# A change to a kernel

A Trainium2 kernel in raw Bass. Each change is traced through the code before it is run; then its result is given, and at the end why.

## The inputs

From the reference program:

~~~python
kernel_name = 'mk_xattn_ffn_d1_seqx_r4_d9d9d3'
~~~

The reference program's inputs, by name, type and shape:

~~~text
x: float32 [16, 256, 512]
ctx_2048: float32 [16, 256, 512]
L0_ffn_gate_up_packed: int32 [2816, 64]
L0_ffn_gate_up_scales: float16 [4, 2816]
L0_ffn_down_packed: int32 [512, 176]
L0_ffn_down_scales: float16 [11, 512]
~~~

## The kernel

This version passes the check below. Parts that the changes do not touch are left out, as marked.

~~~python
import concourse.bass as bass
from concourse import mybir
from contextlib import ExitStack
F32 = mybir.dt.float32
F32R = mybir.dt.float32r
F16 = mybir.dt.float16
U32 = mybir.dt.uint32
ALU = mybir.AluOpType
ACT = mybir.ActivationFunctionType
AXIS_X = mybir.AxisListType.X
P = 128
ROWS_PER_BATCH = 256
J = ROWS_PER_BATCH // P
RT = 2 * J
LN_EPS = 1e-5
RMS_EPS = 1e-6
PE_WHEN = {
    (1, 5): [("scores", 0, 0)], (2, 1): [("scores", 0, 1)], (2, 5): [("scores", 0, 2)], (3, 1): [("scores", 0, 3)],
    (3, 6): [("turn_ctx", 0, 0)], (3, 7): [("turn_ctx", 0, 1)],
    (4, 5): [("mix", 0, 0, 0)], (4, 6): [("mix", 0, 0, 1)], (4, 7): [("mix", 0, 0, 2)], (5, 0): [("mix", 0, 0, 3)],
    (5, 2): [("mix", 0, 1, 0)], (5, 4): [("mix", 0, 1, 1)], (5, 6): [("mix", 0, 1, 2)], (5, 7): [("mix", 0, 1, 3)],
    (6, 1): [("scores", 1, 0)], (6, 5): [("scores", 1, 1)], (7, 1): [("scores", 1, 2)], (7, 5): [("scores", 1, 3)],
# ... lines 23 to 26 left out
DVE_WHEN = {
# ... lines 28 to 36 left out
ACT_WHEN = {
# ... lines 38 to 42 left out
POOL_WHEN = {
# ... lines 44 to 46 left out
    (6, 5): [("exp_lo", 1, 0), ("rstd2", 0)], (7, 1): [("exp_lo", 1, 1)], (7, 5): [("exp_lo", 1, 2)], (8, 1): [("exp_lo", 1, 3)],
    (10, 2): [("rstd2", 1)],
}
def xattn_ffn_kernel(nc, x, ctx_in, gu_packed, gu_scales, dn_packed, dn_scales, out):
    B, S, D = x.shape
    I = dn_scales.shape[0] * P
    G = D // P
    T = I // P
    WG = P // 8
    MACROS = B // 2
    MACRO_ROWS = RT * P
# ... lines 58 to 60 left out
    GROUP_SUMS = T * 2 * G
    HALF_SUMS = GROUP_SUMS // 2
    GU_CHUNKS = [(0, 4), (4, 8), (8, 11)]
    DN_CHUNKS = [(0, 4), (4, 8), (8, 11)]
    CHUNK_USES = [2 * t0 for t0, _ in GU_CHUNKS] + [2 * T + g0 for g0, _ in DN_CHUNKS]
    CHUNK_WORDS = 2 * 4 * D // 8
    es = ExitStack()
    with es:
        def sb(name, shape, dt):
            return es.enter_context(nc.sbuf_tensor(name, shape, dt))
        def sem(name):
            return es.enter_context(nc.semaphore(name))
# ... lines 73 to 79 left out
        minus_half = sb("minus_half", [P, RT], F32)
        x_sb = [sb(f"x_sb{b}", [P, J, D], F32) for b in range(2)]
        ctx_sb = [sb(f"ctx_sb{b}", [P, J, D], F32) for b in range(2)]
        xn_hi = sb("xn_hi", [P, J, D], F32R)
        xn_lo = sb("xn_lo", [P, J, D], F32R)
        ctx_hi = sb("ctx_hi", [P, J, D], F32R)
        ctx_lo = sb("ctx_lo", [P, J, D], F32R)
        work = sb("work", [P, 2, D], F32)
        exp_hi = sb("exp_hi", [P, G, D], F32R)
        exp_lo = sb("exp_lo", [P, G, D], F32R)
        ctxT_hi = sb("ctxT_hi", [P, G, ROWS_PER_BATCH], F32R)
        ctxT_lo = sb("ctxT_lo", [P, G, ROWS_PER_BATCH], F32R)
        x2_new = sb("x2_new", [P, RT, D], F32)
        xT_hi = sb("xT_hi", [P, G, MACRO_ROWS], F32R)
        xT_lo = sb("xT_lo", [P, G, MACRO_ROWS], F32R)
        bn = sb("bn", [P, 2, J, 6], F32)
        mv1 = sb("mv1", [P, J, 2], F32)
        mv2 = sb("mv2", [P, RT, 2], F32)
        var1 = sb("var1", [P, J], F32)
        var2 = sb("var2", [P, RT], F32)
        rstd1 = sb("rstd1", [P, J], F32)
        rstd2 = sb("rstd2", [P, RT], F32)
        neg_max = sb("neg_max", [P, G], F32)
        exp_sum = sb("exp_sum", [P, G], F32)
# ... lines 104 to 107 left out
        with ExitStack() as scratch:
            def tmp(name, shape, dt):
                return scratch.enter_context(nc.sbuf_tensor(name, shape, dt))
# ... lines 111 to 120 left out
        part_b = sb("part_b", [P, 2, MACRO_ROWS], F32)
# ... lines 122 to 124 left out
        HBUF = 2
        h_hi = sb("h_hi", [P, HBUF, MACRO_ROWS], F32R)
        h_lo = sb("h_lo", [P, HBUF, MACRO_ROWS], F32R)
        x2_cur = sb("x2_cur", [P, RT, D], F32)
        square = sb("square", [P, D], F16)
        psD = [es.enter_context(nc.psum_tensor(f"psD{i}", [P, D], F32)) for i in range(RT)]
        psG = [es.enter_context(nc.psum_tensor(f"psG{i}", [P, D], F32)) for i in range(2)]
        psA = [es.enter_context(nc.psum_tensor(f"psA{i}", [P, D], F32)) for i in range(2)]
        turn_banks = [psG[0], psG[1], psA[0], psA[1]]
        x_in = [sem(f"x_in{b}") for b in range(2)]
        ctx_loaded = [sem(f"ctx_loaded{b}") for b in range(2)]
        gu_words_in = sem("gu_words_in")
        dn_words_in = sem("dn_words_in")
# ... lines 138 to 143 left out
        bits_masked = sem("bits_masked")
        decoded = sem("decoded")
# ... lines 146 to 151 left out
        ln1_stats = sem("ln1_stats")
        ln1_aggr = sem("ln1_aggr")
        ln1_var = sem("ln1_var")
        rstd1_done = sem("rstd1_done")
# ... lines 156 to 171 left out
        ln2_stats = sem("ln2_stats")
        ln2_aggr = sem("ln2_aggr")
        ln2_var = sem("ln2_var")
# ... lines 175 to 180 left out
        even_scaled = sem("even_scaled")
        odd_scaled = sem("odd_scaled")
# ... lines 183 to 194 left out
        def wait(eng, semaphore, count):
            if not isinstance(count, int) or count > 0:
                eng.wait_ge(semaphore, count)
        def is_first(m):
            return isinstance(m, int) and m == 0
        def gu_chunk(c):
            t0, t1 = GU_CHUNKS[c]
            words = gu_words[:, :, :].rearrange("p (k t) w -> p k (t w)", k=2)
            return words[:, :, t0 * 64:t1 * 64], 2, (t1 - t0) * 64
        def dn_chunk(c):
            g0, g1 = DN_CHUNKS[c]
            return dn_words[:, :, g0 * WG:g1 * WG], G, (g1 - g0) * WG
        def down_users(m, t):
            before = t - HBUF if t >= HBUF else max(u for u in range(T) if u % HBUF == t % HBUF) - T
            return m * (T * RT) + (before + 1) * RT
        @block.sync
        def _(sp):
            def load_x(a, b):
                sp.dma_start(x_sb[b][:, :, :],
                             x_rows[bass.ds(a * MACRO_ROWS + b * ROWS_PER_BATCH, ROWS_PER_BATCH), :]
                             .rearrange("(j p) d -> p j d", p=P)).then_inc(x_in[b], 16)
# ... lines 216 to 259 left out
        def _(pe):
            def three_passes(bank, stationary, moving, first, last):
                (s_hi, s_lo), (m_hi, m_lo) = stationary, moving
                nc.tensor.matmul(bank, s_hi, m_hi, start=first, stop=False)
                nc.tensor.matmul(bank, s_lo, m_hi, start=False, stop=False)
                return nc.tensor.matmul(bank, s_hi, m_lo, start=False, stop=last)
            def scores(a, b, e):
                q = a * 2 + b
                wait(pe, xn_lo_done, q * J + J)
                wait(pe, ctx_lo_done, q * J + J)
                if e < 2:
                    if b == 0:
                        wait(pe, xT_lo_done, a * G)
                    else:
                        wait(pe, x2_done, q * J)
                else:
                    wait(pe, exp_done, q * G + e - 1)
                for j in range(J):
                    last = three_passes(psA[e % 2][:, :],
                                        (ctx_hi[:, j, e * P:(e + 1) * P], ctx_lo[:, j, e * P:(e + 1) * P]),
                                        (xn_hi[:, j, :], xn_lo[:, j, :]), j == 0, j == J - 1)
                last.then_inc(scores_done, 1)
            def turn_ctx(a, b, pair):
                q = a * 2 + b
                wait(pe, exp_done, q * G + 3 + pair)
                for k in range(2):
                    for j in range(J):
                        e = 2 * pair + k
                        last = nc.tensor.transpose(psA[pair][:, (k * J + j) * P:(k * J + j + 1) * P],
                                                   ctx_sb[b][:, j, e * P:(e + 1) * P], ident32[:, :])
                last.then_inc(ctx_turned, 1)
            def mix(a, b, j, e):
                q = a * 2 + b
                if e == 0:
                    wait(pe, ctxT_lo_done, q * G + G)
                    wait(pe, exp_lo_done, q * G + G)
                last = three_passes(psA[j][:, :],
                                    (ctxT_hi[:, e, j * P:(j + 1) * P], ctxT_lo[:, e, j * P:(j + 1) * P]),
                                    (exp_hi[:, e, :], exp_lo[:, e, :]), e == 0, e == G - 1)
                if e == G - 1:
                    last.then_inc(mix_done, 1)
            def turn_xn2(a):
                wait(pe, xn2_done, a * RT + RT)
                wait(pe, even_scaled, a * HALF_SUMS)
                wait(pe, odd_scaled, a * HALF_SUMS)
                for k in range(G):
                    for rt in range(RT):
                        last = nc.tensor.transpose(turn_banks[k][:, rt * P:(rt + 1) * P],
                                                   ctx_sb[rt // J][:, rt % J, k * P:(k + 1) * P], ident32[:, :])
                    last.then_inc(xn2_turned, 1)
# ... lines 310 to 320 left out
            def down(m, t, rt):
                if rt == 0:
                    wait(pe, h_lo_done, m * T + t + 1)
                if t == 0:
                    wait(pe, final_done, m * RT - RT + rt + 1)
                if is_first(m) and t == 0 and rt == 0:
                    wait(pe, down_lo_done, T)
                cols = slice(rt * P, (rt + 1) * P)
                three_passes(psD[rt][:, :], (h_hi[:, t % HBUF, cols], h_lo[:, t % HBUF, cols]),
                             (down_hi[:, t, :], down_lo[:, t, :]), t == 0, t == T - 1).then_inc(down_done, 1)
            def turn_weights(c):
                wait(pe, reordered, c + 1)
                if c < len(GU_CHUNKS):
                    t0, t1 = GU_CHUNKS[c]
                    for i in range(2 * (t1 - t0)):
                        use = 2 * t0 + i
                        wait(pe, gu_copied, use - RT + 1)
                        for g in range(G):
                            last = nc.tensor.matmul(psD[use % RT][:, g * P:(g + 1) * P],
                                                    values[:, i * D + g * P:i * D + (g + 1) * P], ident16[:, :],
                                                    start=True, stop=True)
                        last.then_inc(weights_turned, 1)
                else:
                    g0, g1 = DN_CHUNKS[c - len(GU_CHUNKS)]
                    wait(pe, diag_made, c - len(GU_CHUNKS) + 1)
                    for g in range(g0, g1):
                        use = 2 * T + g
                        if use - RT < 2 * T:
                            wait(pe, gu_copied, use - RT + 1)
                        else:
                            wait(pe, down_lo_done, g - RT + 1)
                        for o in range(G):
                            at = (o * (g1 - g0) + g - g0) * P
                            last = nc.tensor.matmul(psD[use % RT][:, o * P:(o + 1) * P], values[:, at:at + P],
                                                    diag[:, o, g - g0, :], start=True, stop=True)
                        last.then_inc(weights_turned, 1)
            STEPS = {"scores": scores, "turn_ctx": turn_ctx, "mix": mix}
            def ffn(m, attend):
                for t in range(T):
                    for n in range(2 * G):
                        group_sum(m, t, n)
                        if t == 0 and n % 2 and not is_first(m):
                            down(m - 1, T - 2, n // 2)
                        if t == 1 and n < RT and not is_first(m):
                            down(m - 1, T - 1, n)
                        if t == 2 and n >= RT:
                            down(m, 0, n - RT)
                        if t > 2 and n % 2:
                            down(m, t - 2, n // 2)
                        if attend:
                            for name, *what in PE_WHEN.get((t, n), []):
                                STEPS[name](m + 1, *what)
                if attend:
                    turn_xn2(m + 1)
# ... lines 375 to 378 left out
            for o in range(G):
                last = nc.tensor.matmul(psD[1][:, o * T:(o + 1) * T], dn_scale_rows[:, o * P:(o + 1) * P],
                                        ident16[0:T, 0:T], start=True, stop=True)
            last.then_inc(scales_turned, 1)
            for e in range(G):
                scores(0, 0, e)
            wait(pe, scales_ready, 2)
            turn_weights(0)
            for pair in range(2):
                turn_ctx(0, 0, pair)
            for j in range(J):
                for e in range(G):
                    mix(0, 0, j, e)
            turn_weights(1)
            for e in range(G):
                scores(0, 1, e)
            turn_weights(2)
            for pair in range(2):
                turn_ctx(0, 1, pair)
            for j in range(J):
                for e in range(G):
                    mix(0, 1, j, e)
            turn_weights(3)
            turn_xn2(0)
            turn_weights(4)
            turn_weights(5)
            ffn(0, True)
            with pe.Fori(1, MACROS - 1) as m:
                ffn(m, True)
            ffn(MACROS - 1, False)
            for t in (T - 2, T - 1):
                for rt in range(RT):
                    down(MACROS - 1, t, rt)
        @block.vector
        def _(dve):
            def layer_norm_stats(src, mean_var, var, half, names, q, scale):
                stats_sem, aggr_sem, var_sem = names
                for j in range(J):
                    nc.vector.bn_stats(bn[:, half, j, :], src(j)).then_inc(stats_sem, 1)
                wait(dve, stats_sem, q * J + J)
                nc.vector.memset(var, 0.0)
                for j in range(J):
                    nc.vector.bn_aggr(mean_var[:, j, :], bn[:, half, j, :]).then_inc(aggr_sem, 1)
                wait(dve, aggr_sem, q * J + J)
                nc.vector.tensor_scalar(var, mean_var[:, :, 1], LN_EPS, scale, ALU.add, ALU.mult).then_inc(var_sem, 1)
            def ln1(a, b):
                wait(dve, x_in[b], a * 16 + 16)
                layer_norm_stats(lambda j: x_sb[b][:, j, :], mv1[:, :, :], var1[:, :], 0,
                                 (ln1_stats, ln1_aggr, ln1_var), a * 2 + b, float(D))
            def normalise1(a, b):
                q = a * 2 + b
                wait(dve, rstd1_done, q + 1)
                wait(dve, exp_lo_done, q * G)
                for j in range(J):
                    nc.vector.tensor_scalar(work[:, j, :], x_sb[b][:, j, :], mv1[:, j, 0:1], rstd1[:, j:j + 1],
                                            ALU.subtract, ALU.mult).then_inc(xn_done, 1)
            def maximum(a, b, e):
                q = a * 2 + b
                wait(dve, scores_done, q * G + e + 1)
                nc.vector.tensor_reduce(neg_max[:, e:e + 1], psA[e % 2][:, :], AXIS_X, ALU.max,
                                        negate=True).then_inc(max_done, 1)
            def inverse_sums(a, b):
                q = a * 2 + b
                wait(dve, exp_done, q * G + G)
                nc.vector.reciprocal(inv_sum[:, :], exp_sum[:, :]).then_inc(inv_sum_done, 1)
            def split_ctxT(a, b, pair):
                q = a * 2 + b
                wait(dve, ctx_turned, q * 2 + pair + 1)
                if pair == 0:
                    wait(dve, inv_sum_done, q + 1)
                    wait(dve, mix_done, q * J)
                for k in range(2):
                    e = 2 * pair + k
                    nc.vector.tensor_scalar(ctxT_hi[:, e, :], psA[pair][:, k * 256:(k + 1) * 256],
                                            inv_sum[:, e:e + 1], None, ALU.mult).then_inc(ctxT_hi_done, 1)
                for k in range(2):
                    e = 2 * pair + k
                    wait(dve, ctxT_hi_done, q * G + e + 1)
                    nc.vector.scalar_tensor_tensor(out=ctxT_lo[:, e, :], in0=psA[pair][:, k * 256:(k + 1) * 256],
                                                   scalar=inv_sum[:, e:e + 1], in1=ctxT_hi[:, e, :].bitcast(F32),
                                                   op0=ALU.mult, op1=ALU.subtract).then_inc(ctxT_lo_done, 1)
            def residual(a, b, j):
                q = a * 2 + b
                wait(dve, mix_done, q * J + j + 1)
                wait(dve, x2_copied, a * 16)
                nc.vector.tensor_tensor(x2_new[:, J * b + j, :], psA[j][:, :], x_sb[b][:, j, :],
                                        ALU.add).then_inc(x2_done, 1)
            def ln2(a, b):
                q = a * 2 + b
                wait(dve, x2_done, q * J + J)
                layer_norm_stats(lambda j: x2_new[:, J * b + j, :], mv2[:, J * b:J * b + J, :],
                                 var2[:, J * b:J * b + J], 1, (ln2_stats, ln2_aggr, ln2_var), q, 1.0)
            def normalise2(a, b):
                q = a * 2 + b
                wait(dve, rstd2_done, q + 1)
                for j in range(J):
                    rt = J * b + j
                    nc.vector.tensor_scalar(ctx_sb[b][:, j, :], x2_new[:, rt, :], mv2[:, rt, 0:1],
                                            rstd2[:, rt:rt + 1], ALU.subtract, ALU.mult).then_inc(xn2_done, 1)
            def split_xT(a):
                for k in range(G):
                    wait(dve, xT_hi_done, a * G + k + 1)
                    nc.vector.tensor_tensor(xT_lo[:, k, :], turn_banks[k][:, :], xT_hi[:, k, :].bitcast(F32),
                                            ALU.subtract).then_inc(xT_lo_done, 1)
# ... lines 483 to 503 left out
            def finish(m, rt):
                wait(dve, inv_rms_done, m + 1)
                wait(dve, x2_copied, m * 16 + 16)
                nc.vector.scalar_tensor_tensor(out=x2_cur[:, rt, :], in0=psD[rt][:, :], scalar=inv_rms[:, rt:rt + 1],
                                               in1=x2_cur[:, rt, :], op0=ALU.mult, op1=ALU.add).then_inc(final_done, 1)
            def decode(c):
                words, a, n = gu_chunk(c) if c < len(GU_CHUNKS) else dn_chunk(c - len(GU_CHUNKS))
                wait(dve, gu_words_in if c < len(GU_CHUNKS) else dn_words_in, 16)
                wait(dve, reordered, c)
                def view(t):
                    return t[:, 0:a * n].rearrange("p (a n) -> p a n", a=a)
                for i in range(4):
                    wait(dve, decoded, 4 * c + i)
                    nc.vector.tensor_scalar(view(sign_bits), words, 12 - 4 * i, 0x80008000,
                                            ALU.logical_shift_left, ALU.bitwise_and).then_inc(bits_masked, 1)
                    shift = ALU.logical_shift_left if i < 3 else ALU.logical_shift_right
                    nc.vector.tensor_scalar(view(value_bits), words, abs(9 - 4 * i), 0x0E000E00,
                                            shift, ALU.bitwise_and).then_inc(bits_masked, 1)
                    wait(dve, bits_masked, 2 * (4 * c + i) + 2)
                    nc.vector.tensor_tensor(planes[:, i, 0:a * n], sign_bits[:, 0:a * n], value_bits[:, 0:a * n],
                                            ALU.bitwise_or).then_inc(decoded, 1)
            def down_rest(c):
                for g in range(*DN_CHUNKS[c]):
                    use = 2 * T + g
                    wait(dve, down_hi_done, g + 1)
                    nc.vector.scalar_tensor_tensor(out=down_lo[:, g, :], in0=psD[use % RT][:, :], scalar=16384.0,
                                                   in1=down_hi[:, g, :].bitcast(F32), op0=ALU.mult,
                                                   op1=ALU.subtract).then_inc(down_lo_done, 1)
            STEPS = {"ln1": ln1, "normalise1": normalise1, "maximum": maximum, "inverse_sums": inverse_sums,
                     "split_ctxT": split_ctxT, "residual": residual, "ln2": ln2, "normalise2": normalise2}
            def ffn(m, attend):
                first = is_first(m)
                for t in range(T):
                    for n in range(1, 2 * G, 2):
                        scale_odd(m, t, n)
                        if n == 1 and t > 0:
                            times_up(m, t - 1)
                        if n == 1 and t == 0 and not first:
                            times_up(m - 1, T - 1)
                        if n == 7:
                            silu(m, t)
                        if not first:
                            if (t, n) == (1, 7):
                                mean_squares(m - 1)
                            if (t, n) == (2, 1):
                                finish(m - 1, 0)
                                finish(m - 1, 1)
                            if (t, n) == (2, 3):
                                finish(m - 1, 2)
                                finish(m - 1, 3)
                        if attend:
                            for name, *what in DVE_WHEN.get((t, n), []):
                                STEPS[name](m + 1, *what)
                if attend:
                    split_xT(m + 1)
            ln1(0, 0)
            normalise1(0, 0)
            wait(dve, scales_turned, 1)
            turned = psD[0][:, 0:G * 2 * T].rearrange("p (g k t) -> p g k t", g=G, k=2)
            for k in range(2):
                last = nc.vector.tensor_scalar(gu_scale[:, :, k, :], turned[:, :, k, :], 0.5 if k else 1.0, None, ALU.mult)
# ... lines 565 to 568 left out
            decode(0)
            for e in range(G):
                maximum(0, 0, e)
            decode(1)
            inverse_sums(0, 0)
            for pair in range(2):
                split_ctxT(0, 0, pair)
            for j in range(J):
                residual(0, 0, j)
            ln2(0, 0)
            ln1(0, 1)
            normalise2(0, 0)
            normalise1(0, 1)
            decode(2)
            for e in range(G):
                maximum(0, 1, e)
            decode(3)
            inverse_sums(0, 1)
            for pair in range(2):
                split_ctxT(0, 1, pair)
            for j in range(J):
                residual(0, 1, j)
            ln2(0, 1)
            normalise2(0, 1)
            down_rest(0)
            split_xT(0)
            decode(4)
            down_rest(1)
            decode(5)
            down_rest(2)
            ffn(0, True)
            with dve.Fori(1, MACROS - 1) as m:
                ffn(m, True)
# ... lines 602 to 607 left out
        def _(act):
            def xn_high(a, b):
                q = a * 2 + b
                wait(act, scores_done, q * G)
                for j in range(J):
                    wait(act, xn_done, q * J + j + 1)
                    nc.scalar.activation(xn_hi[:, j, :], work[:, j, :], ACT.Copy).then_inc(xn_hi_done, 1)
            def ctx_high(a, b):
                q = a * 2 + b
                wait(act, ctx_loaded[b], a * 16 + 16)
                wait(act, scores_done, q * G)
                for j in range(J):
                    nc.scalar.activation(ctx_hi[:, j, :], ctx_sb[b][:, j, :], ACT.Copy).then_inc(ctx_hi_done, 1)
            def exponent(a, b, e):
                q = a * 2 + b
                wait(act, max_done, q * G + e + 1)
                wait(act, inv_sum_done, q)
                if e < 2:
                    wait(act, xn_lo_done, q * J + J)
                else:
                    wait(act, exp_lo_done, q * G + e - 1)
                nc.scalar.activation(work[:, e % 2, :], psA[e % 2][:, :], ACT.Exp, bias=neg_max[:, e:e + 1],
                                     accum_out=exp_sum[:, e:e + 1]).then_inc(exp_done, 1)
                wait(act, exp_done, q * G + e + 1)
                wait(act, mix_done, q * J)
                nc.scalar.activation(exp_hi[:, e, :], work[:, e % 2, :], ACT.Copy).then_inc(exp_hi_done, 1)
            def xT_high(a):
                for k in range(G):
                    wait(act, xn2_turned, a * G + k + 1)
                    nc.scalar.activation(xT_hi[:, k, :], turn_banks[k][:, :], ACT.Copy).then_inc(xT_hi_done, 1)
# ... lines 638 to 651 left out
            def squares(m, rt):
                wait(act, down_done, m * (T * RT) + (T - 1) * RT + rt + 1)
                wait(act, mean_sq_done, m)
                wait(act, squares_done, m * RT + rt)
                nc.scalar.activation(square[:, :], psD[rt][:, :], ACT.Square,
                                     accum_out=sq_sum[:, rt:rt + 1]).then_inc(squares_done, 1)
            def reorder(c):
                n = (gu_chunk(c) if c < len(GU_CHUNKS) else dn_chunk(c - len(GU_CHUNKS)))
                n = n[1] * n[2]
                wait(act, decoded, 4 * c + 4)
                wait(act, weights_turned, CHUNK_USES[c])
                nc.scalar.activation(values[:, 0:8 * n].rearrange("p (q i) -> p i q", i=4),
                                     planes[:, :, 0:n].bitcast(F16), ACT.Copy).then_inc(reordered, 1)
            def copy_weights(c):
                if c < len(GU_CHUNKS):
                    t0, t1 = GU_CHUNKS[c]
                    for k in range(2):
                        for t in range(t0, t1):
                            use = 2 * t0 + k * (t1 - t0) + t - t0
                            wait(act, weights_turned, use + 1)
                            nc.scalar.activation(gateupT[:, :, k, t * P:(t + 1) * P],
                                                 psD[use % RT][:, :].rearrange("p (g o) -> p g o", g=G),
                                                 ACT.Copy, scale=16384.0).then_inc(gu_copied, 1)
                else:
                    for g in range(*DN_CHUNKS[c - len(GU_CHUNKS)]):
                        use = 2 * T + g
                        wait(act, weights_turned, use + 1)
                        nc.scalar.activation(down_hi[:, g, :], psD[use % RT][:, :], ACT.Copy,
                                             scale=16384.0).then_inc(down_hi_done, 1)
            STEPS = {"xn_hi": xn_high, "ctx_hi": ctx_high, "exponent": exponent}
            def ffn(m, attend):
                first = is_first(m)
                for t in range(T):
                    for n in range(0, 2 * G, 2):
                        scale_even(m, t, n)
                        if n == 2 and t > 0:
                            h_high(m, t - 1)
                        if n == 2 and t == 0 and not first:
                            h_high(m - 1, T - 1)
                        if n == 4:
                            tanh(m, t)
                        if t == 1 and n >= 4 and not first:
                            squares(m - 1, n - 4)
                            squares(m - 1, n - 3)
                        if attend:
                            for name, *what in ACT_WHEN.get((t, n), []):
                                STEPS[name](m + 1, *what)
                if attend:
                    xT_high(m + 1)
            ctx_high(0, 0)
            xn_high(0, 0)
            reorder(0)
            for e in range(G):
                exponent(0, 0, e)
            copy_weights(0)
            reorder(1)
            ctx_high(0, 1)
            xn_high(0, 1)
            copy_weights(1)
            reorder(2)
            for e in range(G):
                exponent(0, 1, e)
            copy_weights(2)
            reorder(3)
            copy_weights(3)
            xT_high(0)
            reorder(4)
            copy_weights(4)
            reorder(5)
            copy_weights(5)
            ffn(0, True)
            with act.Fori(1, MACROS - 1) as m:
                ffn(m, True)
# ... lines 725 to 729 left out
        def _(pool):
            def rstd_1(a, b):
                q = a * 2 + b
                wait(pool, ln1_var, q + 1)
                nc.gpsimd.tensor_tensor(rstd1[:, :], var1[:, :], minus_half[:, 0:J], ALU.pow).then_inc(rstd1_done, 1)
            def rstd_2(a, b):
                q = a * 2 + b
                wait(pool, ln2_var, q + 1)
                nc.gpsimd.tensor_tensor(rstd2[:, J * b:J * b + J], var2[:, J * b:J * b + J], minus_half[:, 0:J],
                                        ALU.pow).then_inc(rstd2_done, 1)
            def xn_low(a, b):
                q = a * 2 + b
                for j in range(J):
                    wait(pool, xn_hi_done, q * J + j + 1)
                    nc.gpsimd.tensor_tensor(xn_lo[:, j, :], work[:, j, :], xn_hi[:, j, :].bitcast(F32),
                                            ALU.subtract).then_inc(xn_lo_done, 1)
            def ctx_low(a, b):
                q = a * 2 + b
                for j in range(J):
                    wait(pool, ctx_hi_done, q * J + j + 1)
                    nc.gpsimd.tensor_tensor(ctx_lo[:, j, :], ctx_sb[b][:, j, :], ctx_hi[:, j, :].bitcast(F32),
                                            ALU.subtract).then_inc(ctx_lo_done, 1)
            def exp_low(a, b, e):
                q = a * 2 + b
                wait(pool, exp_hi_done, q * G + e + 1)
                nc.gpsimd.tensor_tensor(exp_lo[:, e, :], work[:, e % 2, :], exp_hi[:, e, :].bitcast(F32),
                                        ALU.subtract).then_inc(exp_lo_done, 1)
            def add_parts(m, t, k):
                wait(pool, odd_scaled, m * HALF_SUMS + t * G + 2 * k + 2)
                if k == 0:
                    wait(pool, silu_done, m * T + t)
                else:
                    wait(pool, h_done, m * T + t)
                nc.gpsimd.tensor_tensor(gate_up[:, k, :], part_a[:, k, :], part_b[:, k, :],
                                        ALU.add).then_inc(gate_up_done, 1)
# ... lines 765 to 768 left out
            def inverse_rms(m):
                wait(pool, mean_sq_done, m + 1)
                nc.gpsimd.tensor_tensor(inv_rms[:, :], mean_sq[:, :], minus_half[:, :], ALU.pow).then_inc(inv_rms_done, 1)
            def diagonals(c):
                g0, g1 = DN_CHUNKS[c]
                wait(pool, scales_ready, 2)
                wait(pool, weights_turned, CHUNK_USES[len(GU_CHUNKS) + c] if c else 0)
                for o in range(G):
                    last = nc.gpsimd.tensor_tensor(
                        diag[:, o, 0:g1 - g0, :], ident16[:, :].unsqueeze(1).broadcast_to([P, g1 - g0, P]),
                        dn_scale[:, o, g0:g1].unsqueeze(2).broadcast_to([P, g1 - g0, P]), ALU.mult)
                last.then_inc(diag_made, 1)
            STEPS = {"rstd1": rstd_1, "rstd2": rstd_2, "xn_lo": xn_low, "ctx_lo": ctx_low, "exp_lo": exp_low}
            def ffn(m, attend):
                first = is_first(m)
                for t in range(T):
                    for n in range(2 * G):
                        if n == 3:
                            add_parts(m, t, 0)
                        if n == 4 and t > 0:
                            h_low(m, t - 1)
                        if n == 4 and t == 0 and not first:
                            h_low(m - 1, T - 1)
                        if n == 7:
                            add_parts(m, t, 1)
                        if (t, n) == (1, 7) and not first:
                            inverse_rms(m - 1)
                        if attend:
                            for name, *what in POOL_WHEN.get((t, n), []):
                                STEPS[name](m + 1, *what)
            for ident in (ident32, ident16):
# ... lines 800 to 802 left out
                nc.gpsimd.affine_select(out=ident[:, :], in_=ident[:, :], compare_op=ALU.not_equal, fill=1.0, base=0,
                                        pattern=[[-1, P]], channel_multiplier=1).then_inc(ident_made, 1)
            nc.gpsimd.memset(minus_half[:, :], -0.5).then_inc(ident_made, 1)
            wait(pool, ident_made, 5)
            rstd_1(0, 0)
            ctx_low(0, 0)
            xn_low(0, 0)
            for e in range(G):
                exp_low(0, 0, e)
            rstd_2(0, 0)
            rstd_1(0, 1)
            ctx_low(0, 1)
            xn_low(0, 1)
            for e in range(G):
                exp_low(0, 1, e)
            diagonals(0)
            rstd_2(0, 1)
            diagonals(1)
            diagonals(2)
            ffn(0, True)
            with pool.Fori(1, MACROS - 1) as m:
                ffn(m, True)
# ... lines 825 to 827 left out
_INS = ['x', 'ctx_2048', 'L0_ffn_gate_up_packed', 'L0_ffn_gate_up_scales', 'L0_ffn_down_packed', 'L0_ffn_down_scales']
_OUTS = [((16, 256, 512), 'float32')]
def kernel(**inputs):
# ... lines 831 to 836 left out
    for name in _INS:
# ... lines 838 to 841 left out
        args.append(nc.dram_tensor(f"in_{name}_dram", a.shape, _mybir.dt.from_np(a.dtype), kind="ExternalInput").ap())
    for i, (shape, dtype) in enumerate(_OUTS):
        dt = _mybir.dt.from_np(_np.dtype(dtype))
        args.append(nc.dram_tensor(f"out_{i}_dram", shape, dt, kind="ExternalOutput").ap())
# ... lines 846 to 850 left out
~~~

## The check

Each version is built for the chip and then run in the instruction-level simulator with its race detector on. The run must end, and the outputs must be finite and agree with the reference within bounds. A version can fail by a data race, a semaphore race, a deadlock, NaN or inf, wrong values, a read of memory that it has not written, or a refusal by the build. The simulator fills memory that was never written with NaN and refuses most reads of bytes that still belong to an earlier tile. The race detector takes semaphore waits and drains, with what follows from them, as order. Queue order serves between TensorE's matmuls and transposes, except in the row-tile case below; on another engine it does not order a compute instruction's write after an earlier compute instruction's read, whatever the distance. It also counts as data races, when nothing orders them, two engines on one PSUM bank and 32-partition quadrant, reads included; two matmuls from different row tiles of one tiling mode into one bank and quadrant; and two Pool instructions in which different Q7 cores both read or both write the same 16 partitions, the cores being counted from each operand's start partition. A wait on an engine's compute instruction covers its earlier compute instructions. Most reads of SBUF or PSUM bytes last written under another tensor's name are refused, padding included.

## Change 1, to the kernel above

~~~diff
--- before.py
+++ after.py
@@ -47,6 +47,14 @@
     (6, 5): [("exp_lo", 1, 0), ("rstd2", 0)], (7, 1): [("exp_lo", 1, 1)], (7, 5): [("exp_lo", 1, 2)], (8, 1): [("exp_lo", 1, 3)],
     (10, 2): [("rstd2", 1)],
 }
+PE_PREP = {
+}
+DVE_PREP = {
+}
+ACT_PREP = {
+}
+POOL_PREP = {
+}
 def xattn_ffn_kernel(nc, x, ctx_in, gu_packed, gu_scales, dn_packed, dn_scales, out):
     B, S, D = x.shape
     I = dn_scales.shape[0] * P
@@ -92,12 +100,12 @@
         x2_new = sb("x2_new", [P, RT, D], F32)
         xT_hi = sb("xT_hi", [P, G, MACRO_ROWS], F32R)
         xT_lo = sb("xT_lo", [P, G, MACRO_ROWS], F32R)
-        bn = sb("bn", [P, 2, J, 6], F32)
-        mv1 = sb("mv1", [P, J, 2], F32)
+        bn = sb("bn", [P, 2, RT, 6], F32)
+        mv1 = sb("mv1", [P, RT, 2], F32)
         mv2 = sb("mv2", [P, RT, 2], F32)
-        var1 = sb("var1", [P, J], F32)
+        var1 = sb("var1", [P, RT], F32)
         var2 = sb("var2", [P, RT], F32)
-        rstd1 = sb("rstd1", [P, J], F32)
+        rstd1 = sb("rstd1", [P, RT], F32)
         rstd2 = sb("rstd2", [P, RT], F32)
         neg_max = sb("neg_max", [P, G], F32)
         exp_sum = sb("exp_sum", [P, G], F32)
@@ -127,10 +135,14 @@
         h_lo = sb("h_lo", [P, HBUF, MACRO_ROWS], F32R)
         x2_cur = sb("x2_cur", [P, RT, D], F32)
         square = sb("square", [P, D], F16)
+        def is_first(m):
+            return isinstance(m, int) and m == 0
         psD = [es.enter_context(nc.psum_tensor(f"psD{i}", [P, D], F32)) for i in range(RT)]
         psG = [es.enter_context(nc.psum_tensor(f"psG{i}", [P, D], F32)) for i in range(2)]
         psA = [es.enter_context(nc.psum_tensor(f"psA{i}", [P, D], F32)) for i in range(2)]
         turn_banks = [psG[0], psG[1], psA[0], psA[1]]
+        def banks(a, b):
+            return psG if is_first(a) and b == 1 else psA
         x_in = [sem(f"x_in{b}") for b in range(2)]
         ctx_loaded = [sem(f"ctx_loaded{b}") for b in range(2)]
         gu_words_in = sem("gu_words_in")
@@ -195,8 +207,6 @@
         def wait(eng, semaphore, count):
             if not isinstance(count, int) or count > 0:
                 eng.wait_ge(semaphore, count)
-        def is_first(m):
-            return isinstance(m, int) and m == 0
         def gu_chunk(c):
             t0, t1 = GU_CHUNKS[c]
             words = gu_words[:, :, :].rearrange("p (k t) w -> p k (t w)", k=2)
@@ -270,12 +280,12 @@
                 if e < 2:
                     if b == 0:
                         wait(pe, xT_lo_done, a * G)
-                    else:
+                    elif not is_first(a):
                         wait(pe, x2_done, q * J)
                 else:
                     wait(pe, exp_done, q * G + e - 1)
                 for j in range(J):
-                    last = three_passes(psA[e % 2][:, :],
+                    last = three_passes(banks(a, b)[e % 2][:, :],
                                         (ctx_hi[:, j, e * P:(e + 1) * P], ctx_lo[:, j, e * P:(e + 1) * P]),
                                         (xn_hi[:, j, :], xn_lo[:, j, :]), j == 0, j == J - 1)
                 last.then_inc(scores_done, 1)
@@ -285,7 +295,7 @@
                 for k in range(2):
                     for j in range(J):
                         e = 2 * pair + k
-                        last = nc.tensor.transpose(psA[pair][:, (k * J + j) * P:(k * J + j + 1) * P],
+                        last = nc.tensor.transpose(banks(a, b)[pair][:, (k * J + j) * P:(k * J + j + 1) * P],
                                                    ctx_sb[b][:, j, e * P:(e + 1) * P], ident32[:, :])
                 last.then_inc(ctx_turned, 1)
             def mix(a, b, j, e):
@@ -293,7 +303,7 @@
                 if e == 0:
                     wait(pe, ctxT_lo_done, q * G + G)
                     wait(pe, exp_lo_done, q * G + G)
-                last = three_passes(psA[j][:, :],
+                last = three_passes(banks(a, b)[j][:, :],
                                     (ctxT_hi[:, e, j * P:(j + 1) * P], ctxT_lo[:, e, j * P:(j + 1) * P]),
                                     (exp_hi[:, e, :], exp_lo[:, e, :]), e == 0, e == G - 1)
                 if e == G - 1:
@@ -354,7 +364,7 @@
                             last = nc.tensor.matmul(psD[use % RT][:, o * P:(o + 1) * P], values[:, at:at + P],
                                                     diag[:, o, g - g0, :], start=True, stop=True)
                         last.then_inc(weights_turned, 1)
-            STEPS = {"scores": scores, "turn_ctx": turn_ctx, "mix": mix}
+            STEPS = {"scores": scores, "turn_ctx": turn_ctx, "mix": mix, "turn_weights": turn_weights}
             def ffn(m, attend):
                 for t in range(T):
                     for n in range(2 * G):
@@ -367,6 +377,9 @@
                             down(m, 0, n - RT)
                         if t > 2 and n % 2:
                             down(m, t - 2, n // 2)
+                        if is_first(m):
+                            for name, *what in PE_PREP.get((t, n), []):
+                                STEPS[name](*what)
                         if attend:
                             for name, *what in PE_WHEN.get((t, n), []):
                                 STEPS[name](m + 1, *what)
@@ -382,26 +395,28 @@
             last.then_inc(scales_turned, 1)
             for e in range(G):
                 scores(0, 0, e)
+            for pair in range(2):
+                turn_ctx(0, 0, pair)
             wait(pe, scales_ready, 2)
             turn_weights(0)
-            for pair in range(2):
-                turn_ctx(0, 0, pair)
+            scores(0, 1, 0)
+            scores(0, 1, 1)
             for j in range(J):
                 for e in range(G):
                     mix(0, 0, j, e)
+            scores(0, 1, 2)
+            scores(0, 1, 3)
             turn_weights(1)
-            for e in range(G):
-                scores(0, 1, e)
-            turn_weights(2)
             for pair in range(2):
                 turn_ctx(0, 1, pair)
+            turn_weights(2)
             for j in range(J):
                 for e in range(G):
                     mix(0, 1, j, e)
             turn_weights(3)
-            turn_xn2(0)
             turn_weights(4)
             turn_weights(5)
+            turn_xn2(0)
             ffn(0, True)
             with pe.Fori(1, MACROS - 1) as m:
                 ffn(m, True)
@@ -411,31 +426,32 @@
                     down(MACROS - 1, t, rt)
         @block.vector
         def _(dve):
-            def layer_norm_stats(src, mean_var, var, half, names, q, scale):
+            def layer_norm_stats(src, mean_var, var, stats, names, q, scale):
                 stats_sem, aggr_sem, var_sem = names
                 for j in range(J):
-                    nc.vector.bn_stats(bn[:, half, j, :], src(j)).then_inc(stats_sem, 1)
+                    nc.vector.bn_stats(stats[:, j, :], src(j)).then_inc(stats_sem, 1)
                 wait(dve, stats_sem, q * J + J)
                 nc.vector.memset(var, 0.0)
                 for j in range(J):
-                    nc.vector.bn_aggr(mean_var[:, j, :], bn[:, half, j, :]).then_inc(aggr_sem, 1)
+                    nc.vector.bn_aggr(mean_var[:, j, :], stats[:, j, :]).then_inc(aggr_sem, 1)
                 wait(dve, aggr_sem, q * J + J)
                 nc.vector.tensor_scalar(var, mean_var[:, :, 1], LN_EPS, scale, ALU.add, ALU.mult).then_inc(var_sem, 1)
             def ln1(a, b):
                 wait(dve, x_in[b], a * 16 + 16)
-                layer_norm_stats(lambda j: x_sb[b][:, j, :], mv1[:, :, :], var1[:, :], 0,
-                                 (ln1_stats, ln1_aggr, ln1_var), a * 2 + b, float(D))
+                layer_norm_stats(lambda j: x_sb[b][:, j, :], mv1[:, J * b:J * b + J, :], var1[:, J * b:J * b + J],
+                                 bn[:, 0, J * b:J * b + J, :], (ln1_stats, ln1_aggr, ln1_var), a * 2 + b, float(D))
             def normalise1(a, b):
                 q = a * 2 + b
                 wait(dve, rstd1_done, q + 1)
                 wait(dve, exp_lo_done, q * G)
                 for j in range(J):
-                    nc.vector.tensor_scalar(work[:, j, :], x_sb[b][:, j, :], mv1[:, j, 0:1], rstd1[:, j:j + 1],
+                    nc.vector.tensor_scalar(work[:, j, :], x_sb[b][:, j, :], mv1[:, J * b + j, 0:1],
+                                            rstd1[:, J * b + j:J * b + j + 1],
                                             ALU.subtract, ALU.mult).then_inc(xn_done, 1)
             def maximum(a, b, e):
                 q = a * 2 + b
                 wait(dve, scores_done, q * G + e + 1)
-                nc.vector.tensor_reduce(neg_max[:, e:e + 1], psA[e % 2][:, :], AXIS_X, ALU.max,
+                nc.vector.tensor_reduce(neg_max[:, e:e + 1], banks(a, b)[e % 2][:, :], AXIS_X, ALU.max,
                                         negate=True).then_inc(max_done, 1)
             def inverse_sums(a, b):
                 q = a * 2 + b
@@ -449,25 +465,26 @@
                     wait(dve, mix_done, q * J)
                 for k in range(2):
                     e = 2 * pair + k
-                    nc.vector.tensor_scalar(ctxT_hi[:, e, :], psA[pair][:, k * 256:(k + 1) * 256],
+                    nc.vector.tensor_scalar(ctxT_hi[:, e, :], banks(a, b)[pair][:, k * 256:(k + 1) * 256],
                                             inv_sum[:, e:e + 1], None, ALU.mult).then_inc(ctxT_hi_done, 1)
                 for k in range(2):
                     e = 2 * pair + k
                     wait(dve, ctxT_hi_done, q * G + e + 1)
-                    nc.vector.scalar_tensor_tensor(out=ctxT_lo[:, e, :], in0=psA[pair][:, k * 256:(k + 1) * 256],
+                    nc.vector.scalar_tensor_tensor(out=ctxT_lo[:, e, :], in0=banks(a, b)[pair][:, k * 256:(k + 1) * 256],
                                                    scalar=inv_sum[:, e:e + 1], in1=ctxT_hi[:, e, :].bitcast(F32),
                                                    op0=ALU.mult, op1=ALU.subtract).then_inc(ctxT_lo_done, 1)
             def residual(a, b, j):
                 q = a * 2 + b
                 wait(dve, mix_done, q * J + j + 1)
                 wait(dve, x2_copied, a * 16)
-                nc.vector.tensor_tensor(x2_new[:, J * b + j, :], psA[j][:, :], x_sb[b][:, j, :],
+                nc.vector.tensor_tensor(x2_new[:, J * b + j, :], banks(a, b)[j][:, :], x_sb[b][:, j, :],
                                         ALU.add).then_inc(x2_done, 1)
             def ln2(a, b):
                 q = a * 2 + b
                 wait(dve, x2_done, q * J + J)
                 layer_norm_stats(lambda j: x2_new[:, J * b + j, :], mv2[:, J * b:J * b + J, :],
-                                 var2[:, J * b:J * b + J], 1, (ln2_stats, ln2_aggr, ln2_var), q, 1.0)
+                                 var2[:, J * b:J * b + J], bn[:, 1, J * b:J * b + J, :],
+                                 (ln2_stats, ln2_aggr, ln2_var), q, 1.0)
             def normalise2(a, b):
                 q = a * 2 + b
                 wait(dve, rstd2_done, q + 1)
@@ -530,7 +547,7 @@
                                                    in1=down_hi[:, g, :].bitcast(F32), op0=ALU.mult,
                                                    op1=ALU.subtract).then_inc(down_lo_done, 1)
             STEPS = {"ln1": ln1, "normalise1": normalise1, "maximum": maximum, "inverse_sums": inverse_sums,
-                     "split_ctxT": split_ctxT, "residual": residual, "ln2": ln2, "normalise2": normalise2}
+                     "split_ctxT": split_ctxT, "residual": residual, "ln2": ln2, "normalise2": normalise2, "decode": decode, "down_rest": down_rest}
             def ffn(m, attend):
                 first = is_first(m)
                 for t in range(T):
@@ -551,6 +568,9 @@
                             if (t, n) == (2, 3):
                                 finish(m - 1, 2)
                                 finish(m - 1, 3)
+                        if is_first(m):
+                            for name, *what in DVE_PREP.get((t, n), []):
+                                STEPS[name](*what)
                         if attend:
                             for name, *what in DVE_WHEN.get((t, n), []):
                                 STEPS[name](m + 1, *what)
@@ -558,6 +578,7 @@
                     split_xT(m + 1)
             ln1(0, 0)
             normalise1(0, 0)
+            ln1(0, 1)
             wait(dve, scales_turned, 1)
             turned = psD[0][:, 0:G * 2 * T].rearrange("p (g k t) -> p g k t", g=G, k=2)
             for k in range(2):
@@ -569,20 +590,20 @@
             decode(0)
             for e in range(G):
                 maximum(0, 0, e)
-            decode(1)
             inverse_sums(0, 0)
             for pair in range(2):
                 split_ctxT(0, 0, pair)
+            normalise1(0, 1)
+            decode(1)
+            maximum(0, 1, 0)
+            maximum(0, 1, 1)
             for j in range(J):
                 residual(0, 0, j)
             ln2(0, 0)
-            ln1(0, 1)
+            maximum(0, 1, 2)
+            maximum(0, 1, 3)
+            decode(2)
             normalise2(0, 0)
-            normalise1(0, 1)
-            decode(2)
-            for e in range(G):
-                maximum(0, 1, e)
-            decode(3)
             inverse_sums(0, 1)
             for pair in range(2):
                 split_ctxT(0, 1, pair)
@@ -590,11 +611,12 @@
                 residual(0, 1, j)
             ln2(0, 1)
             normalise2(0, 1)
+            decode(3)
+            decode(4)
             down_rest(0)
+            decode(5)
+            down_rest(1)
             split_xT(0)
-            decode(4)
-            down_rest(1)
-            decode(5)
             down_rest(2)
             ffn(0, True)
             with dve.Fori(1, MACROS - 1) as m:
@@ -626,7 +648,7 @@
                     wait(act, xn_lo_done, q * J + J)
                 else:
                     wait(act, exp_lo_done, q * G + e - 1)
-                nc.scalar.activation(work[:, e % 2, :], psA[e % 2][:, :], ACT.Exp, bias=neg_max[:, e:e + 1],
+                nc.scalar.activation(work[:, e % 2, :], banks(a, b)[e % 2][:, :], ACT.Exp, bias=neg_max[:, e:e + 1],
                                      accum_out=exp_sum[:, e:e + 1]).then_inc(exp_done, 1)
                 wait(act, exp_done, q * G + e + 1)
                 wait(act, mix_done, q * J)
@@ -678,7 +700,7 @@
                         wait(act, weights_turned, use + 1)
                         nc.scalar.activation(down_hi[:, g, :], psD[use % RT][:, :], ACT.Copy,
                                              scale=16384.0).then_inc(down_hi_done, 1)
-            STEPS = {"xn_hi": xn_high, "ctx_hi": ctx_high, "exponent": exponent}
+            STEPS = {"xn_hi": xn_high, "ctx_hi": ctx_high, "exponent": exponent, "reorder": reorder, "copy_weights": copy_weights}
             def ffn(m, attend):
                 first = is_first(m)
                 for t in range(T):
@@ -693,31 +715,34 @@
                         if t == 1 and n >= 4 and not first:
                             squares(m - 1, n - 4)
                             squares(m - 1, n - 3)
+                        if is_first(m):
+                            for name, *what in ACT_PREP.get((t, n), []):
+                                STEPS[name](*what)
                         if attend:
                             for name, *what in ACT_WHEN.get((t, n), []):
                                 STEPS[name](m + 1, *what)
                 if attend:
                     xT_high(m + 1)
+            xn_high(0, 0)
             ctx_high(0, 0)
-            xn_high(0, 0)
-            reorder(0)
             for e in range(G):
                 exponent(0, 0, e)
+            reorder(0)
+            ctx_high(0, 1)
+            xn_high(0, 1)
             copy_weights(0)
             reorder(1)
-            ctx_high(0, 1)
-            xn_high(0, 1)
+            for e in range(G):
+                exponent(0, 1, e)
             copy_weights(1)
             reorder(2)
-            for e in range(G):
-                exponent(0, 1, e)
             copy_weights(2)
             reorder(3)
             copy_weights(3)
-            xT_high(0)
             reorder(4)
             copy_weights(4)
             reorder(5)
+            xT_high(0)
             copy_weights(5)
             ffn(0, True)
             with act.Fori(1, MACROS - 1) as m:
@@ -731,7 +756,8 @@
             def rstd_1(a, b):
                 q = a * 2 + b
                 wait(pool, ln1_var, q + 1)
-                nc.gpsimd.tensor_tensor(rstd1[:, :], var1[:, :], minus_half[:, 0:J], ALU.pow).then_inc(rstd1_done, 1)
+                nc.gpsimd.tensor_tensor(rstd1[:, J * b:J * b + J], var1[:, J * b:J * b + J], minus_half[:, 0:J],
+                                        ALU.pow).then_inc(rstd1_done, 1)
             def rstd_2(a, b):
                 q = a * 2 + b
                 wait(pool, ln2_var, q + 1)
@@ -778,7 +804,7 @@
                         diag[:, o, 0:g1 - g0, :], ident16[:, :].unsqueeze(1).broadcast_to([P, g1 - g0, P]),
                         dn_scale[:, o, g0:g1].unsqueeze(2).broadcast_to([P, g1 - g0, P]), ALU.mult)
                 last.then_inc(diag_made, 1)
-            STEPS = {"rstd1": rstd_1, "rstd2": rstd_2, "xn_lo": xn_low, "ctx_lo": ctx_low, "exp_lo": exp_low}
+            STEPS = {"rstd1": rstd_1, "rstd2": rstd_2, "xn_lo": xn_low, "ctx_lo": ctx_low, "exp_lo": exp_low, "diagonals": diagonals}
             def ffn(m, attend):
                 first = is_first(m)
                 for t in range(T):
@@ -793,6 +819,9 @@
                             add_parts(m, t, 1)
                         if (t, n) == (1, 7) and not first:
                             inverse_rms(m - 1)
+                        if is_first(m):
+                            for name, *what in POOL_PREP.get((t, n), []):
+                                STEPS[name](*what)
                         if attend:
                             for name, *what in POOL_WHEN.get((t, n), []):
                                 STEPS[name](m + 1, *what)
@@ -805,14 +834,14 @@
             nc.gpsimd.memset(minus_half[:, :], -0.5).then_inc(ident_made, 1)
             wait(pool, ident_made, 5)
             rstd_1(0, 0)
+            rstd_1(0, 1)
+            xn_low(0, 0)
             ctx_low(0, 0)
-            xn_low(0, 0)
             for e in range(G):
                 exp_low(0, 0, e)
+            xn_low(0, 1)
+            ctx_low(0, 1)
             rstd_2(0, 0)
-            rstd_1(0, 1)
-            ctx_low(0, 1)
-            xn_low(0, 1)
             for e in range(G):
                 exp_low(0, 1, e)
             diagonals(0)
~~~

### Trace

1. Hunks in order.
 - Four empty tables `PE_PREP`, `DVE_PREP`, `ACT_PREP`, `POOL_PREP`.
 - `bn`, `mv1`, `var1`, `rstd1` go from J=2 to RT=4 row tiles.
 - `is_first` moves up; `banks(a, b)` picks psG for (0,1), otherwise psA.
 - `scores`, `turn_ctx`, `mix`, `maximum`, `split_ctxT`, `residual`, `exponent` use `banks`; `scores` drops `x2_done` for (0,1).
 - The `STEPS` dictionaries grow, with PREP loops in each `ffn`.
 - The PE prologue is reordered; `turn_xn2(0)` goes last.
 - `layer_norm_stats` takes a stats slice; `ln1`, `normalise1`, `ln2`, `rstd_1` index by b.
 - The DVE, ACT and Pool prologues are reordered.

2. Names and tables. `is_first` stands before `banks`, whose psG and psA exist when it is called. The PREP loops iterate `{}.get(..., [])`, so they emit nothing. In the dynamic loop m is no int, so `is_first(m)` is false; `m + 1` never selects psG, and `ffn(0)` passes a=1. Only (0,1) is affected.

3. Space. `bn` grows by 2·2·6·4 = 96 B, `mv1` by 16, `var1` by 8, `rstd1` by 8: 128 B per partition. The total cannot be formed from the printed allocations; the growth is small.

4. Statistics. Does `ln1(0, 1)`, now straight after `normalise1(0, 0)`, overwrite live data? It writes rows 2..3 of `bn[:, 0]`, `mv1`, `var1`, while (0,0) holds rows 0..1. Later, (1,0) rewrites `mv1` 0..1 after `wait(dve, stats_sem, q * J + J)`, which covers the earlier `normalise1` on the same engine. The memset of `var` follows the `rstd1_done` wait of the earlier `normalise1`, hence Pool's read. `aggr_sem` covers memset before the `tensor_scalar`. `rstd_1` writing `rstd1` is behind `ln1_var`, a later DVE instruction than the old read. The `var1` and `rstd1` slices are [P, 2]-shaped as before, and `minus_half[:, 0:J]` matches.

5. First attention half.
 - DVE runs ln1(0,0), normalise1(0,0), ln1(0,1), scales, decode(0). normalise1(0,0) needs rstd1_done 1 from Pool's first step. Pool's second step needs ln1_var 2, which DVE gives before any wait on xn_low.
 - ACT xn_high and ctx_high feed Pool xn_low and ctx_low, then PE scores 0 and 1. Scores 2 and 3 wait exp_done 1 and 2. Exponents need max_done from DVE after decode(0), which needs only words and `reordered` 0.
 - So `reorder(0)` moving behind the exponents closes no cycle: decode(0) does not wait on it.
 - `turn_ctx(0,0)` waits exp_done 3 and 4, the last readers of psA[0] and psA[1].

6. Second half's inputs. `normalise1(0, 1)` writes `work`: it waits exp_lo_done 4, which follows exp_hi_done 4 and so ACT's reads. rstd1_done 2 is early. ACT then runs ctx_high and xn_high with scores_done 4, past PE's reads of `ctx_hi` and `xn_hi`; PE had waited Pool's lows, so Pool's reads are past too. Pool xn_low and ctx_low (0,1) wait the highs, giving xn_lo_done 4 and ctx_lo_done 4 for `scores(0, 1, 0)`.

7. Removed wait. Can `scores(0,1,0)` and `scores(0,1,1)` race on their banks without x2_done? They write psG[0] and psG[1]; the scale turns are on psD[0] and, as printed, psD[1], and the weight turns on psD. No printed earlier step names psG. `neg_max[0]` rewritten by maximum(0,1,0) follows scores_done 5, issued after PE waited exp_done 4, so the old bias reads are finished.

8. PE against ACT.
 - `turn_weights(0)` needs reordered 1. Uses 4..7 need gu_copied 1..4 from copy_weights(0), behind xn_high(0,1), which needs normalise1(0,1), after split_ctxT(0,0), after turn_ctx(0,0), already issued. No cycle.
 - `reorder(1)` waits decoded 8 and weights_turned 8. decode(1) precedes maximum(0,1,0).
 - `exponent(0,1,0)`: max_done 5, inv_sum_done 1, xn_lo_done 4, then mix_done 2. PE runs mix(0,0) before scores(0,1,2), which waits exp_done 5; mix needs ctxT_lo_done 4 and exp_lo_done 4, available.
 - exponent(0,1,2) waits exp_lo_done 5, from Pool after `rstd_2(0, 0)`, needing ln2_var 1. DVE runs residual(0,0) and ln2(0,0) before maximum(0,1,2), so it arrives.
 - `turn_weights(1)` follows scores(0,1,3); uses 8..11 need gu_copied 5..8, and use 12 needs 9 from copy_weights(1) after the exponents, whose scores are already issued.

9. psG reuse. Scores 2 and 3 overwrite psG[0] and psG[1] after exp_done 5 and 6, each exponent having waited the matching maximum. turn_ctx(0,1) waits 7 and 8. split_ctxT waits ctx_turned 3 and 4, plus mix_done 2 for `ctxT`. mix(0,1) waits ctxT_lo_done 8. residual waits mix_done 3 and 4. `inv_sum` is rewritten after exp_done 8, whose chain passed mix_done 2 and thus the old reads.

10. normalise2(0,0) writes `ctx_sb[0]`. rstd2_done 1 follows ctx_low(0,0) on Pool; Pool waited ctx_hi_done; ctx_turned 2 was waited on DVE. For b=1, Pool runs ctx_low(0,1), rstd_2(0,0), exp_low(0,1), diagonals(0), rstd_2(0,1); diagonals(0) needs only scales_ready. Closed the same way with ctx_turned 4.

11. Weight tail. CHUNK_USES = 0, 8, 16, 22, 26, 30.
 - PE turn_weights(2) uses 16..21 wait gu_copied 13..18; copy_weights(1) gives 16, copy_weights(2) the rest after reorder(2), which decode(2) feeds.
 - decode(3) follows normalise2(0,1); reorder(3) has decoded 16, weights_turned 22. decode(4) needs reordered 4: met by reorder(3), no down_rest needed.
 - turn_weights(3) uses 22..25 wait gu_copied 19..22. copy_weights(3) gives down_hi_done 4; down_rest(0) gives down_lo_done 4. turn_weights(4) waits down_lo_done 1..4, reordered 5, diag_made 2 (weights_turned 26).
 - decode(5), reorder(5) (weights_turned 30), down_rest(1) from copy_weights(4). turn_weights(5) waits down_lo_done 5..7, reordered 6, diag_made 3.
 - Does ACT's `xT_high(0)` before copy_weights(5) block PE? turn_weights(5) needs only copies already made; then turn_xn2(0) runs, xT_high follows, split_xT(0), copy_weights(5), down_rest(2). It ends.

12. turn_xn2(0) writes all four turn banks after xn2_done 4, which DVE reaches past residual's psA and psG reads. scores(1,0) waits xT_lo_done 4 before psA again.

13. The scratch region is freed and its bytes serve `part_b`, `h_hi`, `x2_cur` later. PE has waited reordered 6 and diag_made 3 before group sums, so writers fed by those sums are ordered after the scratch reads. copy_x2's and group_sum's waits are left out; split_xT(0) used to precede decode(4), so it could not have guarded the scratch. For m ≥ 1 group_sum comes directly after turn_xn2, where a wait on xT_lo is needed anyway.

14. Weighing. No cycle, unordered access or unwritten read emerged. The riskiest new access is `scores(0, 1, 0)` into psG[0] without `x2_done`; psG is unused before it, and `wait(pe, exp_done, q * G + e - 1)` closes its reuse. The left-out waits and space are the residual doubt. The forecast is that the check passes.

Verdict before the run: it passes the check (chance of passing: 85 in 100).

### Result

The version passed the check.

## Why change 1 passed

A near version failed with a data race:

~~~text
RaceCondition: Single-core race (core 0)
READ(dn_words) without proper synchronization with prior op WRITE(part_b) which is DVE instruction #119, but this READ is only synchronized with DVE instructions through #118.
[cut]
~~~

From that version to this one:

~~~diff
--- before.py
+++ after.py
@@ -49,16 +49,10 @@
 }
 PE_PREP = {
-    (0, 3): [("turn_weights", 3)], (0, 7): [("turn_weights", 4)], (1, 5): [("turn_weights", 5)],
 }
 DVE_PREP = {
-    (0, 3): [("decode", 4)], (0, 5): [("down_rest", 0)], (1, 1): [("decode", 5)], (1, 3): [("down_rest", 1)],
-    (1, 7): [("down_rest", 2)],
 }
 ACT_PREP = {
-    (0, 4): [("copy_weights", 3)], (0, 6): [("reorder", 4)], (1, 2): [("copy_weights", 4)], (1, 4): [("reorder", 5)],
-    (1, 6): [("copy_weights", 5)],
 }
 POOL_PREP = {
-    (0, 5): [("diagonals", 1)], (1, 3): [("diagonals", 2)],
 }
 def xattn_ffn_kernel(nc, x, ctx_in, gu_packed, gu_scales, dn_packed, dn_scales, out):
@@ -420,4 +414,7 @@
                 for e in range(G):
                     mix(0, 1, j, e)
+            turn_weights(3)
+            turn_weights(4)
+            turn_weights(5)
             turn_xn2(0)
             ffn(0, True)
@@ -616,5 +613,10 @@
             normalise2(0, 1)
             decode(3)
+            decode(4)
+            down_rest(0)
+            decode(5)
+            down_rest(1)
             split_xT(0)
+            down_rest(2)
             ffn(0, True)
             with dve.Fori(1, MACROS - 1) as m:
@@ -736,6 +738,11 @@
             reorder(2)
             copy_weights(2)
+            reorder(3)
+            copy_weights(3)
+            reorder(4)
+            copy_weights(4)
+            reorder(5)
             xT_high(0)
-            reorder(3)
+            copy_weights(5)
             ffn(0, True)
             with act.Fori(1, MACROS - 1) as m:
@@ -840,4 +847,6 @@
             diagonals(0)
             rstd_2(0, 1)
+            diagonals(1)
+            diagonals(2)
             ffn(0, True)
             with pool.Fori(1, MACROS - 1) as m:
~~~

The risky place is the storage freed by `scratch`: `part_b` is declared after that block, and the near version's message shows that it shares bytes with `dn_words`. There the `DVE_PREP` entries ran `("decode", 4)` at (0, 3) and `("decode", 5)` at (1, 1), each after the `scale_odd` call of that slot. The message reports a read of `dn_words` behind an unfinished write of `part_b` by DVE instruction #119. The reader is likely a `tensor_scalar` of `decode`; the message does not name it. Waiting would only have ordered a read of lost words.

Here `decode(4)` and `decode(5)` stand before `ffn(0, True)`, so every printed read of `dn_words` precedes the odd scaling. Queue position alone would not order those later writes. In `decode(5)` the last trip runs `wait(dve, bits_masked, 2 * (4 * c + i) + 2)`, a wait for 48, covering its reads of the words. PE's `wait(pe, reordered, c + 1)` for 6 adds a chain before the group sums. The deciding rule comes from the check: semaphore waits order accesses, and DVE queue order does not order a write after an earlier read. For real reuse of the bytes, the code's own sequence must also finish the old reads first.

On a chip. No chip run of this version is shown, and a pass in the simulator leaves that open.

The trace in hindsight. The forecast was right. Step 13 decided it: PE waits `reordered` 6 and `diag_made` 3 before the group sums, so writers fed by them follow the scratch reads; step 11 shows that the moved decodes finish without a cycle. Step 13 rested on the left-out bodies of `group_sum` and `scale_odd`, and its remark about m ≥ 1 is a guess on a left-out wait. It missed the nearer printed guard, DVE's own `bits_masked` wait. Step 14 put the greatest risk on psG instead. The pass settles the doubt about left-out waits for the simulator only.

To carry over. When preparation work moves into a loop whose buffers reuse a freed scratch region, find the first write of each overlapping buffer. Check that every old read on the writing engine precedes it in the code, and that every old read is covered by a semaphore wait or a drain.
